# Reordering of the weight preparation and the Vector engine's setup work in the CIN tower kernel

A Trainium2 kernel in raw Bass, reviewed for correctness before it was run.

## The reference

~~~python
import numpy as np
import jax
import jax.numpy as jnp
def _softmax(x, axis=-1):
    return jax.nn.softmax(x, axis=axis)
def _gelu(x):
    return jax.nn.gelu(x, approximate=True)
def _silu(x):
    return jax.nn.silu(x)
def _sigmoid(x):
    return jax.nn.sigmoid(x)
def _layernorm(x, axis=-1, eps=1e-05):
    m = jnp.mean(x, axis=axis, keepdims=True)
    v = jnp.var(x, axis=axis, keepdims=True)
    return (x - m) / jnp.sqrt(v + eps)
def _scatter_add(tgt, idx, src, axis=0):
    return tgt.at[idx].add(src)
def _segment_sum(src, seg, n):
    return jax.ops.segment_sum(src, seg, n)
kernel_name = 'mk_dlrm_tower_d1_rec_r8_67a9bd'
def setup_inputs(seed: int=0):
    np.random.seed(seed)
    _w = jnp.asarray
    def _rec_inputs():
        import jax
        import jax.numpy as jnp
        _tk = jax.random.key(seed)
        dense_ctx = jax.random.normal(jax.random.fold_in(_tk, 190), (512, 16), jnp.float32)
        ids = jnp.stack([jax.random.randint(jax.random.fold_in(_tk, 200 + f), (512,), 0, v, jnp.int32) for f, v in enumerate([1250, 1000, 12500, 12500, 125000, 1000, 125000, 12500, 125000, 1000, 1250, 12500, 12500, 1000, 1000, 125000, 125000, 1250, 125000, 1000, 12500, 1250, 12500, 12500, 1250, 1000])], axis=1)
        tbl_0 = 0.05 * jax.random.normal(jax.random.fold_in(_tk, 500 + 0), (1250, 32), jnp.float32)
        tbl_1 = 0.05 * jax.random.normal(jax.random.fold_in(_tk, 500 + 1), (1000, 32), jnp.float32)
        tbl_2 = 0.05 * jax.random.normal(jax.random.fold_in(_tk, 500 + 2), (12500, 32), jnp.float32)
        tbl_3 = 0.05 * jax.random.normal(jax.random.fold_in(_tk, 500 + 3), (12500, 32), jnp.float32)
        tbl_4 = 0.05 * jax.random.normal(jax.random.fold_in(_tk, 500 + 4), (125000, 32), jnp.float32)
        tbl_5 = 0.05 * jax.random.normal(jax.random.fold_in(_tk, 500 + 5), (1000, 32), jnp.float32)
        tbl_6 = 0.05 * jax.random.normal(jax.random.fold_in(_tk, 500 + 6), (125000, 32), jnp.float32)
        tbl_7 = 0.05 * jax.random.normal(jax.random.fold_in(_tk, 500 + 7), (12500, 32), jnp.float32)
        tbl_8 = 0.05 * jax.random.normal(jax.random.fold_in(_tk, 500 + 8), (125000, 32), jnp.float32)
        tbl_9 = 0.05 * jax.random.normal(jax.random.fold_in(_tk, 500 + 9), (1000, 32), jnp.float32)
        tbl_10 = 0.05 * jax.random.normal(jax.random.fold_in(_tk, 500 + 10), (1250, 32), jnp.float32)
        tbl_11 = 0.05 * jax.random.normal(jax.random.fold_in(_tk, 500 + 11), (12500, 32), jnp.float32)
        tbl_12 = 0.05 * jax.random.normal(jax.random.fold_in(_tk, 500 + 12), (12500, 32), jnp.float32)
        tbl_13 = 0.05 * jax.random.normal(jax.random.fold_in(_tk, 500 + 13), (1000, 32), jnp.float32)
        tbl_14 = 0.05 * jax.random.normal(jax.random.fold_in(_tk, 500 + 14), (1000, 32), jnp.float32)
        tbl_15 = 0.05 * jax.random.normal(jax.random.fold_in(_tk, 500 + 15), (125000, 32), jnp.float32)
        tbl_16 = 0.05 * jax.random.normal(jax.random.fold_in(_tk, 500 + 16), (125000, 32), jnp.float32)
        tbl_17 = 0.05 * jax.random.normal(jax.random.fold_in(_tk, 500 + 17), (1250, 32), jnp.float32)
        tbl_18 = 0.05 * jax.random.normal(jax.random.fold_in(_tk, 500 + 18), (125000, 32), jnp.float32)
        tbl_19 = 0.05 * jax.random.normal(jax.random.fold_in(_tk, 500 + 19), (1000, 32), jnp.float32)
        tbl_20 = 0.05 * jax.random.normal(jax.random.fold_in(_tk, 500 + 20), (12500, 32), jnp.float32)
        tbl_21 = 0.05 * jax.random.normal(jax.random.fold_in(_tk, 500 + 21), (1250, 32), jnp.float32)
        tbl_22 = 0.05 * jax.random.normal(jax.random.fold_in(_tk, 500 + 22), (12500, 32), jnp.float32)
        tbl_23 = 0.05 * jax.random.normal(jax.random.fold_in(_tk, 500 + 23), (12500, 32), jnp.float32)
        tbl_24 = 0.05 * jax.random.normal(jax.random.fold_in(_tk, 500 + 24), (1250, 32), jnp.float32)
        tbl_25 = 0.05 * jax.random.normal(jax.random.fold_in(_tk, 500 + 25), (1000, 32), jnp.float32)
        _rk = jax.random.fold_in(_tk, 7)
        W_top1 = 0.0606339 * jax.random.normal(jax.random.fold_in(_tk, 801), (272, 512), jnp.float32)
        W_top2 = 0.0441942 * jax.random.normal(jax.random.fold_in(_tk, 802), (512, 256), jnp.float32)
        W_top3 = 0.0625 * jax.random.normal(jax.random.fold_in(_tk, 803), (256, 1), jnp.float32)
        b_top1 = jnp.zeros((512,), jnp.float32)
        b_top2 = jnp.zeros((256,), jnp.float32)
        return (dense_ctx, ids, tbl_0, tbl_1, tbl_2, tbl_3, tbl_4, tbl_5, tbl_6, tbl_7, tbl_8, tbl_9, tbl_10, tbl_11, tbl_12, tbl_13, tbl_14, tbl_15, tbl_16, tbl_17, tbl_18, tbl_19, tbl_20, tbl_21, tbl_22, tbl_23, tbl_24, tbl_25, W_top1, b_top1, W_top2, b_top2, W_top3)
    dense_ctx, ids, tbl_0, tbl_1, tbl_2, tbl_3, tbl_4, tbl_5, tbl_6, tbl_7, tbl_8, tbl_9, tbl_10, tbl_11, tbl_12, tbl_13, tbl_14, tbl_15, tbl_16, tbl_17, tbl_18, tbl_19, tbl_20, tbl_21, tbl_22, tbl_23, tbl_24, tbl_25, W_top1, b_top1, W_top2, b_top2, W_top3 = _rec_inputs()
    def _L0_rec_setup():
        import jax, jax.numpy as jnp
        import numpy as np
        M_FIELDS = 26
        H1 = 128
        H2 = 128
        BATCH = 256
        EMB_K = 32
        def _cin_layer(x_prev, x0, W, b):
            return jnp.einsum('bik,bjk,hij->bhk', x_prev, x0, W) + b[None, :, None]
        key = jax.random.key(seed)
        k0, k1, k2, k3, k4 = jax.random.split(key, 5)
        inputs = jax.random.normal(k0, (BATCH, M_FIELDS, EMB_K), dtype=jnp.float32)
        W1 = jax.random.normal(k1, (H1, M_FIELDS, M_FIELDS), dtype=jnp.float32) * 0.05
        b1 = jax.random.normal(k2, (H1,), dtype=jnp.float32) * 0.05
        W2 = jax.random.normal(k3, (H2, H1, M_FIELDS), dtype=jnp.float32) * 0.05
        b2 = jax.random.normal(k4, (H2,), dtype=jnp.float32) * 0.05
        return {'inputs': inputs, 'W1': W1, 'b1': b1, 'W2': W2, 'b2': b2}
    _L0_rec_all = _L0_rec_setup()
    _L0_rec_in = {k: v for k, v in _L0_rec_all.items() if k in ('W1', 'b1', 'W2', 'b2')}
    del _L0_rec_all
    return {'dense_ctx': dense_ctx, 'ids': ids, 'tbl_0': tbl_0, 'tbl_1': tbl_1, 'tbl_2': tbl_2, 'tbl_3': tbl_3, 'tbl_4': tbl_4, 'tbl_5': tbl_5, 'tbl_6': tbl_6, 'tbl_7': tbl_7, 'tbl_8': tbl_8, 'tbl_9': tbl_9, 'tbl_10': tbl_10, 'tbl_11': tbl_11, 'tbl_12': tbl_12, 'tbl_13': tbl_13, 'tbl_14': tbl_14, 'tbl_15': tbl_15, 'tbl_16': tbl_16, 'tbl_17': tbl_17, 'tbl_18': tbl_18, 'tbl_19': tbl_19, 'tbl_20': tbl_20, 'tbl_21': tbl_21, 'tbl_22': tbl_22, 'tbl_23': tbl_23, 'tbl_24': tbl_24, 'tbl_25': tbl_25, 'W_top1': W_top1, 'b_top1': b_top1, 'W_top2': W_top2, 'b_top2': b_top2, 'W_top3': W_top3, 'L0_rec_W1': _L0_rec_in['W1'], 'L0_rec_b1': _L0_rec_in['b1'], 'L0_rec_W2': _L0_rec_in['W2'], 'L0_rec_b2': _L0_rec_in['b2']}
def reference(dense_ctx, ids, tbl_0, tbl_1, tbl_2, tbl_3, tbl_4, tbl_5, tbl_6, tbl_7, tbl_8, tbl_9, tbl_10, tbl_11, tbl_12, tbl_13, tbl_14, tbl_15, tbl_16, tbl_17, tbl_18, tbl_19, tbl_20, tbl_21, tbl_22, tbl_23, tbl_24, tbl_25, W_top1, b_top1, W_top2, b_top2, W_top3, L0_rec_W1, L0_rec_b1, L0_rec_W2, L0_rec_b2):
    import jax
    import jax.numpy as jnp
    def _L0_rec_ref(inputs, W1, b1, W2, b2):
        import jax, jax.numpy as jnp
        import numpy as np
        M_FIELDS = 26
        H1 = 128
        H2 = 128
        BATCH = 256
        EMB_K = 32
        def _cin_layer(x_prev, x0, W, b):
            return jnp.einsum('bik,bjk,hij->bhk', x_prev, x0, W) + b[None, :, None]
        x1 = _cin_layer(inputs, inputs, W1, b1)
        x2 = _cin_layer(x1, inputs, W2, b2)
        res = jnp.concatenate([x1, x2], axis=1)
        return jnp.sum(res, axis=-1)
    e = jnp.stack([tbl_0[ids[:, 0]], tbl_1[ids[:, 1]], tbl_2[ids[:, 2]], tbl_3[ids[:, 3]], tbl_4[ids[:, 4]], tbl_5[ids[:, 5]], tbl_6[ids[:, 6]], tbl_7[ids[:, 7]], tbl_8[ids[:, 8]], tbl_9[ids[:, 9]], tbl_10[ids[:, 10]], tbl_11[ids[:, 11]], tbl_12[ids[:, 12]], tbl_13[ids[:, 13]], tbl_14[ids[:, 14]], tbl_15[ids[:, 15]], tbl_16[ids[:, 16]], tbl_17[ids[:, 17]], tbl_18[ids[:, 18]], tbl_19[ids[:, 19]], tbl_20[ids[:, 20]], tbl_21[ids[:, 21]], tbl_22[ids[:, 22]], tbl_23[ids[:, 23]], tbl_24[ids[:, 24]], tbl_25[ids[:, 25]]], axis=1)
    z = _L0_rec_ref(e, L0_rec_W1, L0_rec_b1, L0_rec_W2, L0_rec_b2)
    z = z.reshape(z.shape[0], -1)
    h = jnp.concatenate([z, dense_ctx], axis=1)
    h = jnp.maximum(h @ W_top1 + b_top1, 0.0)
    h = jnp.maximum(h @ W_top2 + b_top2, 0.0)
    y = h @ W_top3
    return y
_drawn_inputs = setup_inputs
def setup_inputs(seed=0):
    import zlib
    import numpy as np
    out = dict(_drawn_inputs(seed))
    spreads = {'b_top1': (0.0, 2.0), 'b_top2': (0.0, 0.8)}
    factors = {'tbl_0': 8.0,
     'tbl_1': 8.0,
     'tbl_2': 8.0,
     'tbl_3': 8.0,
     'tbl_4': 8.0,
     'tbl_5': 8.0,
     'tbl_6': 8.0,
     'tbl_7': 8.0,
     'tbl_8': 8.0,
     'tbl_9': 8.0,
     'tbl_10': 8.0,
     'tbl_11': 8.0,
     'tbl_12': 8.0,
     'tbl_13': 8.0,
     'tbl_14': 8.0,
     'tbl_15': 8.0,
     'tbl_16': 8.0,
     'tbl_17': 8.0,
     'tbl_18': 8.0,
     'tbl_19': 8.0,
     'tbl_20': 8.0,
     'tbl_21': 7.843,
     'tbl_22': 8.0,
     'tbl_23': 8.0,
     'tbl_24': 8.0,
     'tbl_25': 8.0,
     'L0_rec_W1': 7.989,
     'L0_rec_W2': 4.2,
     'dense_ctx': 5.94}
    for name, (base, spread) in spreads.items():
        noise = np.random.default_rng([zlib.crc32(name.encode()), seed]).standard_normal(out[name].shape)
        drawn = base * np.exp(spread * noise) if base else spread * noise
        out[name] = jnp.asarray(drawn.astype(out[name].dtype))
    for name, factor in factors.items():
        out[name] = (out[name] * factor).astype(out[name].dtype)
    return out
~~~

## The kernel before

This version passed the check below.

~~~python
import concourse.bass as bass
from concourse import mybir
from contextlib import ExitStack
def dlrm_cin_tower(nc, x, out):
    fp32 = mybir.dt.float32
    i32 = mybir.dt.int32
    ALU = mybir.AluOpType
    ACT = mybir.ActivationFunctionType
    P = 128
    B, F = x["ids"].shape
    K = x["tbl_0"].shape[1]
    H = x["L0_rec_W1"].shape[0]
    DC = x["dense_ctx"].shape[1]
    O1 = x["W_top2"].shape[0]
    O2 = x["W_top3"].shape[0]
    T = B // P
    Q = P // K
    NG = P // Q
    HF = F // 2
    OFF = HF * (HF - 1) // 2
    NP = HF + OFF
    ONE = OFF
    EF = NP + 1
    MA = EF + F
    PB = MA
    NS = MA + NP
    DB = NP + 1
    DX = DB + NP
    ND = DX + HF * HF
    GP = 4
    NB = NG // GP
    RING = 4
    JG = -(-F // 4)
    W_AT_ONCE = 4
    C1, C2 = O1 // P, O2 // P
    PARTS = [0, HF, F - 6, F - 2, F]
    NPART = len(PARTS) - 1
    MC = HF - HF // 2
    def off(n):
        return OFF - n * (n + 1) // 2
    def run(n, half):
        return off(n), OFF - off(n) + 1 - half + n + 1
    def moved_to(n, half):
        return (MA, NP)[half] if n == 0 else 0
    ROWS = (NP + 1, NP)
    TALL = (MA + run(0, 0)[1], NP + run(0, 1)[1])
    SQ = (ONE + 1, OFF)
    COLS = HF + MC
    ctx = ExitStack()
    with ctx:
        def sb(name, shape, dt=fp32):
            return ctx.enter_context(nc.sbuf_tensor(name, shape, dt))
        def sem(name):
            return ctx.enter_context(nc.semaphore(name))
        idx = sb("idx", [P, T, F], i32)
        E = sb("E", [P, T, F, K])
        late = sb("late", [P, NS * NG + 2 * JG * P + 2 * (2 + C1 + C2) * P])
        taken = [0]
        def part(n):
            taken[0] += n * P
            return late[:, taken[0] - n * P:taken[0]].rearrange("p (n b) -> p n b", b=P)
        D = late[:, 0:F * ND].rearrange("p (j n) -> p j n", n=ND)
        PT1 = late[:, 0:NS * NG].rearrange("p (s g) -> p s g", g=NG)
        taken[0] = NS * NG
        PT = [sb("PT0", [P, NS, NG]), PT1]
        BD = [sb(f"BD{i}", [P, NG, Q * F]) for i in range(2)]
        CA = [sb(f"CA{i}", [P, F, P]) for i in range(2)]
        CB = [sb(f"CB{i}", [P, F, P]) for i in range(2)]
        G4 = [part(JG) for i in range(2)]
        w1 = sb("w1", [H, F, F])
        w2 = CA[1][:, :, :].rearrange("p a b -> p (a b)").rearrange("p (m j) -> p m j", j=F)
        w2T = CB[1]
        VP = []
        for rows in TALL:
            at = sum(v.shape[1] * v.shape[2] for v in VP)
            VP.append(CA[1][:, :, :].rearrange("p a b -> p (a b)")[:, at:at + HF * rows].rearrange(
                "p (j n) -> p j n", n=rows))
        PS = CB[1][:, :, :].rearrange("p a b -> p (a b)")[:, 0:HF ** 3].rearrange("p (j y x) -> p j y x", y=HF, x=HF)
        S = sb("S", [H, ND])
        V = [sb("VA", [TALL[0], COLS, H]), sb("VB", [TALL[1], COLS, H])]
        W1G = sb("W1G", [4 * F, JG, H])
        ident = sb("ident", [P, P])
        wt1 = sb("wt1", [P, 2, O1])
        wt1d = sb("wt1d", [DC, O1])
        wt2 = sb("wt2", [P, C1, O2])
        wt3 = sb("wt3", [P, C2])
        bt1 = sb("bt1", [P, C1])
        bt2 = sb("bt2", [P, C2])
        b12 = sb("b12", [P, 2])
        b12k = sb("b12k", [P, 2])
        dn = sb("dn", [P, T, DC])
        dT = sb("dT", [DC, T, P])
        z = [part(2) for i in range(2)]
        h1 = [part(C1) for i in range(2)]
        h2 = [part(C2) for i in range(2)]
        y = sb("y", [1, T, P])
        bank = [ctx.enter_context(nc.psum_tensor(f"bank{i}", [P, 512], fp32)) for i in range(8)]
        ids_in, w1_in, w2_in, b12_in, b1_in = sem("ids_in"), sem("w1_in"), sem("w2_in"), sem("b12_in"), sem("b1_in")
        top_in, dn_in = sem("top_in"), sem("dn_in")
        gathered = [[sem(f"gathered{t}_{p}") for p in range(len(PARTS) - 1)] for t in range(T)]
        ident_zero, ident_ok = sem("ident_zero"), sem("ident_ok")
        b12k_ok = sem("b12k_ok")
        s_ready = sem("s_ready")
        bd_zero = sem("bd_zero")
        prep_ps = sem("prep_ps")
        prep_sb = sem("prep_sb")
        cross_ok = sem("cross_ok")
        inner_ok = sem("inner_ok")
        chain = sem("chain")
        e_ok = sem("e_ok")
        bd_ok = sem("bd_ok")
        pair_ok = sem("pair_ok")
        c_ps = sem("c_ps")
        c_sb = sem("c_sb")
        g_in = [sem(f"g_in{i}") for i in range(2)]
        m_in = [[sem(f"m_in{h}_{i}") for i in range(2)] for h in range(2)]
        f_done = sem("f_done")
        z_ok = sem("z_ok")
        l1_ps, l1_ok = sem("l1_ps"), sem("l1_ok")
        l2_ps, l2_ok = sem("l2_ps"), sem("l2_ok")
        l3_ps, y_ok, y_out = sem("l3_ps"), sem("y_ok"), sem("y_out")
        prep = ([("w2T", j) for j in range(0, F, W_AT_ONCE)] + [("d", 0)] + [("D", j) for j in range(F)]
                + [("w1", s) for s in range(0, JG, W_AT_ONCE)])
        late_cross = [(h, c) for h in range(2) for c in range(0, HF, W_AT_ONCE)]
        late_inner = [(h, c) for h in range(2) for c in list(range(HF, COLS - 1, W_AT_ONCE)) + [COLS - 1]]
        N_CROSS = len(prep) + len(late_cross)
        N_ALL = N_CROSS + len(late_inner)
        N_W2T = -(-F // W_AT_ONCE)
        UNITS = 2 * NB
        MOVES = HF // 2
        def prep_bank(n):
            return bank[4 + n % RING] if n < N_CROSS else bank[6 + n % 2]
        def prep_free(n):
            return n - (RING if n < N_CROSS else 2) + 1
        def late_cols(c):
            return min(W_AT_ONCE, (HF if c < HF else COLS - 1 if c < COLS - 1 else COLS) - c)
        def late_rows(h, c):
            return TALL[h] if c == COLS - 1 else ROWS[h]
        def g_rows(s):
            return min(4, F - 4 * s)
        block = ctx.enter_context(nc.Block())
        @block.sync
        def _(sp):
            sp.dma_start(idx[:, :, :], x["ids"].rearrange("(t p) f -> p t f", p=P)).then_inc(ids_in, 16)
            sp.dma_start(w2[:, :, :], x["L0_rec_W2"][:, :, :]).then_inc(w2_in, 16)
            sp.dma_start(w1[:, :, :], x["L0_rec_W1"][:, :, :]).then_inc(w1_in, 16)
            b1c = x["L0_rec_b1"].rearrange("(h o) -> h o", o=1)
            b2c = x["L0_rec_b2"].rearrange("(h o) -> h o", o=1)
            sp.dma_start(S[:, ONE:ONE + 1], b1c).then_inc(b1_in, 16)
            sp.dma_start(b12[:, 0:1], b1c).then_inc(b12_in, 16)
            sp.dma_start(b12[:, 1:2], b2c).then_inc(b12_in, 16)
            sp.dma_start(dn[:, :, :], x["dense_ctx"].rearrange("(t p) c -> p t c", p=P)).then_inc(dn_in, 16)
            sp.dma_start(wt1[:, :, :], x["W_top1"][0:2 * P, :].rearrange("(c p) o -> p c o", p=P)).then_inc(top_in, 16)
            sp.dma_start(wt1d[:, :], x["W_top1"][2 * P:, :]).then_inc(top_in, 16)
            sp.dma_start(wt2[:, :, :], x["W_top2"].rearrange("(p c) o -> p c o", c=C1)).then_inc(top_in, 16)
            sp.dma_start(wt3[:, :], x["W_top3"].rearrange("(p c) o -> p (c o)", c=C2)).then_inc(top_in, 16)
            sp.dma_start(bt1[:, :], x["b_top1"].rearrange("(p c) -> p c", c=C1)).then_inc(top_in, 16)
            sp.dma_start(bt2[:, :], x["b_top2"].rearrange("(p c) -> p c", c=C2)).then_inc(top_in, 16)
            for t in range(T):
                C = (CA[t % 2], CB[t % 2])
                for half in range(2):
                    sp.wait_ge(c_sb, UNITS * t + NB * (half + 1))
                    for n in range(MOVES):
                        r0, k = run(n, half)
                        r1, c = moved_to(n, half), half * HF
                        sp.dma_start(C[half][r1:r1 + k, c + HF - 1 - n, :],
                                     C[half][r0:r0 + k, c + n, :]).then_inc(m_in[half][t % 2], 16)
                    if half:
                        continue
                    if t == 0:
                        sp.wait_ge(prep_ps, N_ALL)
                    if t >= 2:
                        sp.wait_ge(f_done, t - 1)
                    for q in range(4):
                        n = len(range(q, F, 4))
                        sp.dma_start(G4[t % 2][q * F:(q + 1) * F, 0:n, :],
                                     CA[t % 2][EF:EF + F, q::4, :]).then_inc(g_in[t % 2], 16)
            sp.wait_ge(y_ok, T)
            sp.dma_start(out.rearrange("b o -> o b"), y[:, :, :].rearrange("o t p -> o (t p)")).then_inc(y_out, 16)
            sp.wait_ge(y_out, 16)
        @block.gpsimd
        def _(pool):
            nc.gpsimd.memset(ident[:, :], 0.0).then_inc(ident_zero, 1)
            pool.wait_ge(ident_zero, 1)
            nc.gpsimd.affine_select(out=ident[:, :], in_=ident[:, :], compare_op=ALU.not_equal, fill=1.0, base=0,
                                    pattern=[[-1, P]], channel_multiplier=1).then_inc(ident_ok, 1)
            pool.wait_ge(ids_in, 16)
            for t in range(T):
                for p, (lo, hi) in enumerate(zip(PARTS, PARTS[1:])):
                    for f in range(lo, hi):
                        pool.indirect_dma_start(
                            out=E[:, t, f, :], out_offset=None, in_=x[f"tbl_{f}"][:, :],
                            in_offset=bass.IndirectOffsetOnAxis(ap=idx[:, t, f:f + 1], axis=0),
                        ).then_inc(gathered[t][p], 16)
        @block.vector
        def _(dve):
            links = [0]
            def link(ins):
                links[0] += 1
                ins.then_inc(chain, 1)
                dve.wait_ge(chain, links[0])
            for i in range(2):
                last = nc.vector.memset(BD[i][:, :, :], 0.0)
            last.then_inc(bd_zero, 1)
            dve.wait_ge(w1_in, 16)
            wf = w1[:, :, :].rearrange("p i j -> p (i j)")
            for half, base, sq in ((0, 0, SQ[0]), (HF, DB, DB + SQ[1])):
                d0 = half * (F + 1)
                nc.vector.tensor_copy(S[:, sq:sq + HF], wf[:, d0:d0 + (HF - 1) * (F + 1) + 1:F + 1])
                for n in range(1, HF):
                    nc.vector.tensor_tensor(S[:, base + off(n):base + off(n) + n], w1[:, half:half + n, half + n],
                                            w1[:, half + n, half:half + n], ALU.add)
            nc.vector.tensor_tensor(S[:, DX:].rearrange("p (a b) -> p a b", b=HF), w1[:, 0:HF, HF:],
                                    w1[:, HF:, 0:HF].rearrange("p b a -> p a b"), ALU.add).then_inc(s_ready, 1)
            dve.wait_ge(b12_in, 32)
            nc.vector.tensor_scalar(b12k[:, :], b12[:, :], float(K), None, ALU.mult).then_inc(b12k_ok, 1)
            def pairs(t):
                buf = PT[t % 2]
                if t == 1:
                    dve.wait_ge(prep_ps, N_ALL)
                if t >= 2:
                    dve.wait_ge(c_ps, UNITS * (t - 1))
                if t < 2:
                    nc.vector.memset(buf[:, ONE, :], 1.0)
                for p, (lo, hi) in enumerate(zip(PARTS, PARTS[1:])):
                    dve.wait_ge(gathered[t][p], 16 * (hi - lo))
                    nc.vector.transpose(buf[:, EF + lo:EF + hi, :].rearrange("p f g -> p (f g)"),
                                        E[:, t, lo:hi, :].rearrange("p f k -> p (f k)")).then_inc(e_ok, 1)
                    dve.wait_ge(e_ok, t * NPART + p + 1)
                    first, base = (EF, 0) if hi <= HF else (EF + HF, PB)
                    a, b = (lo, hi) if hi <= HF else (lo - HF, hi - HF)
                    e = buf[:, first:first + HF, :]
                    sq = base + SQ[base > 0]
                    last = nc.vector.tensor_tensor(buf[:, sq + a:sq + b, :], e[:, a:b, :], e[:, a:b, :], ALU.mult)
                    for n in range(max(a, 1), b):
                        last = nc.vector.tensor_tensor(buf[:, base + off(n):base + off(n) + n, :], e[:, 0:n, :],
                                                       e[:, n:n + 1, :].to_broadcast([P, n, NG]), ALU.mult)
                    last.then_inc(pair_ok, 1)
            Df = D[:, :, :].rearrange("p j n -> p (j n)")
            def add_cross():
                dve.wait_ge(prep_sb, len(prep))
                X = D[:, :, DX:].rearrange("p j (a b) -> p j a b", b=HF)
                sa, sb_ = SQ[0], DB + SQ[1]
                last = None
                for n in range(HF):
                    nc.vector.tensor_tensor(D[:, HF:, sa + n], D[:, HF:, sa + n], X[:, n, n, :], ALU.add)
                    nc.vector.tensor_tensor(D[:, 0:HF, sb_ + n], D[:, 0:HF, sb_ + n], X[:, HF + n, :, n], ALU.add)
                for order in range(2):
                    for n in range(1, HF):
                        a = D[:, HF:, off(n):off(n) + n]
                        b = D[:, 0:HF, DB + off(n):DB + off(n) + n]
                        xa, xb = ((X[:, 0:n, n, :].rearrange("p x b -> p b x"),
                                   X[:, HF:HF + n, :, n].rearrange("p x a -> p a x")),
                                  (X[:, n, 0:n, :].rearrange("p x b -> p b x"), X[:, HF + n, :, 0:n]))[order]
                        nc.vector.tensor_tensor(a, a, xa, ALU.add)
                        last = nc.vector.tensor_tensor(b, b, xb, ALU.add)
                    if order == 0:
                        link(last)
                last.then_inc(cross_ok, 1)
            def inner():
                for h, (j0, base) in enumerate(((0, 0), (HF, DB))):
                    link(nc.vector.memset(VP[h][:, :, :], 0.0))
                for h, (j0, base) in enumerate(((0, 0), (HF, DB))):
                    vp, sq = VP[h], SQ[h]
                    vf = vp.rearrange("p j n -> p (j n)")
                    for n in range(1, HF):
                        run_n = D[:, j0:j0 + n, base + off(n):base + off(n) + n]
                        last = nc.vector.tensor_tensor(PS[:, n, 0:n, 0:n], run_n, run_n.rearrange("p y x -> p x y"),
                                                       ALU.add)
                        nc.vector.tensor_tensor(vp[:, n, off(n):off(n) + n], D[:, j0 + n, base + off(n):base + off(n) + n],
                                                D[:, j0:j0 + n, base + sq + n], ALU.add)
                        first = j0 * ND + base + off(n)
                        nc.vector.tensor_tensor(vp[:, n, sq:sq + n], D[:, j0 + n, base + sq:base + sq + n],
                                                Df[:, first:first + (n - 1) * (ND + 1) + 1:ND + 1], ALU.add)
                    link(last)
                    for n in range(1, HF - 1):
                        nc.vector.tensor_tensor(vp[:, n + 1:, off(n):off(n) + n],
                                                D[:, j0 + n + 1:j0 + HF, base + off(n):base + off(n) + n],
                                                PS[:, n + 1:, n, 0:n], ALU.add)
                    first = j0 * ND + base + sq
                    last = nc.vector.tensor_copy(vf[:, sq::TALL[h] + 1][:, 0:HF],
                                                 Df[:, first:first + (HF - 1) * (ND + 1) + 1:ND + 1])
                    if h == 0:
                        last = nc.vector.tensor_copy(vp[:, :, ONE], D[:, 0:HF, ONE])
                    link(last)
                    for n in range(MOVES):
                        r0, k = run(n, h)
                        r1 = moved_to(n, h)
                        last = nc.vector.tensor_copy(vp[:, HF - 1 - n, r1:r1 + k], vp[:, n, r0:r0 + k])
                last.then_inc(inner_ok, 1)
            add_cross()
            pairs(0)
            inner()
            for t in range(1, T):
                pairs(t)
        @block.scalar
        def _(act):
            def empty(plan, first):
                for n, (kind, j) in enumerate(plan, first):
                    act.wait_ge(prep_ps, n + 1)
                    src = prep_bank(n)
                    if kind == "d":
                        dst, src = dT[:, :, :], src[0:DC, 0:T * P].rearrange("c (t p) -> c t p", p=P)
                    elif kind == "D":
                        dst, src = D[:, j, :], src[:, 0:ND]
                    else:
                        full = {"w2T": w2T, "w1": W1G}[kind]
                        m = min(W_AT_ONCE, full.shape[1] - j)
                        dst = full[:, j:j + m, :]
                        src = src[0:full.shape[0], 0:m * P].rearrange("p (j h) -> p j h", h=H)
                    nc.scalar.copy(dst, src).then_inc(prep_sb, 1)
            def empty_late(plan, first):
                for n, (h, c) in enumerate(plan, first):
                    act.wait_ge(prep_ps, n + 1)
                    m, rows = late_cols(c), late_rows(h, c)
                    nc.scalar.copy(V[h][0:rows, c:c + m, :], prep_bank(n)[0:rows, 0:m * P].rearrange(
                        "p (j h) -> p j h", h=H)).then_inc(prep_sb, 1)
            def block_diagonal(t):
                act.wait_ge(e_ok, NPART * (t + 1))
                if t == 0:
                    act.wait_ge(bd_zero, 1)
                if t >= 2:
                    act.wait_ge(c_ps, UNITS * (t - 1))
                for q in range(Q):
                    rows = slice(q * K, (q + 1) * K)
                    last = nc.scalar.copy(BD[t % 2][rows, :, q * F:(q + 1) * F],
                                          PT[t % 2][rows, EF:EF + F, :].rearrange("p f g -> p g f"))
                last.then_inc(bd_ok, 1)
            def moments(t):
                if t >= 2:
                    act.wait_ge(f_done, t - 1)
                for n in range(UNITS):
                    u = UNITS * t + n
                    act.wait_ge(c_ps, u + 1)
                    C, rows = ((CA, MA), (CB, NP))[n // NB]
                    g0 = (n % NB) * GP
                    dst = C[t % 2][0:rows, :, :].rearrange("s j (q g) -> s g q j", q=Q)[:, g0:g0 + GP, :, :]
                    src = bank[u % RING][0:rows, 0:GP * Q * F].rearrange("s (g q j) -> s g q j", g=GP, q=Q)
                    nc.scalar.copy(dst, src).then_inc(c_sb, 1)
            def z_out(t):
                act.wait_ge(f_done, t + 1)
                if t == 0:
                    act.wait_ge(b12k_ok, 1)
                if t >= 2:
                    act.wait_ge(l1_ps, t - 1)
                zb = bank[4 + t % 2]
                nc.scalar.activation(z[t % 2][:, 0, :], zb[:, P:2 * P], ACT.Identity, bias=b12k[:, 0:1])
                nc.scalar.activation(z[t % 2][:, 1, :], zb[:, 0:P], ACT.Identity, bias=b12k[:, 1:2]).then_inc(z_ok, 1)
            def relu(dst, src, bias, n):
                for c in range(n):
                    last = nc.scalar.activation(dst[:, c, :], src[:, c * P:(c + 1) * P], ACT.Relu,
                                                bias=bias[:, c:c + 1])
                return last
            def l1_out(t):
                act.wait_ge(l1_ps, t + 1)
                if t == 0:
                    act.wait_ge(top_in, 16 * 6)
                if t >= 2:
                    act.wait_ge(l2_ps, t - 1)
                relu(h1[t % 2], bank[6], bt1, C1).then_inc(l1_ok, 1)
            def l2_out(t):
                act.wait_ge(l2_ps, t + 1)
                if t >= 2:
                    act.wait_ge(l3_ps, t - 1)
                relu(h2[t % 2], bank[7], bt2, C2).then_inc(l2_ok, 1)
            def l3_out(t):
                act.wait_ge(l3_ps, t + 1)
                nc.scalar.copy(y[:, t, :], bank[7][0:1, 2 * P:3 * P]).then_inc(y_ok, 1)
            empty(prep, 0)
            block_diagonal(0)
            moments(0)
            empty_late(late_cross, len(prep))
            empty_late(late_inner, N_CROSS)
            for t in range(1, T):
                block_diagonal(t)
                z_out(t - 1)
                moments(t)
                l1_out(t - 1)
                l2_out(t - 1)
                l3_out(t - 1)
            z_out(T - 1)
            l1_out(T - 1)
            l2_out(T - 1)
            l3_out(T - 1)
        @block.tensor
        def _(pe):
            def fill(plan, first):
                for n, (kind, j) in enumerate(plan, first):
                    if n >= RING:
                        pe.wait_ge(prep_sb, n - RING + 1)
                    ps = prep_bank(n)
                    if kind == "w2T":
                        for i in range(j, min(j + W_AT_ONCE, F)):
                            last = nc.tensor.transpose(ps[:, (i - j) * P:(i - j + 1) * P], w2[:, :, i], ident[:, :])
                    elif kind == "d":
                        pe.wait_ge(dn_in, 16)
                        for t in range(T):
                            last = nc.tensor.transpose(ps[0:DC, t * P:(t + 1) * P], dn[:, t, :], ident[:, :])
                    elif kind == "D":
                        if j == 0:
                            pe.wait_ge(prep_sb, N_W2T)
                            pe.wait_ge(s_ready, 1)
                            pe.wait_ge(b1_in, 16)
                        last = nc.tensor.matmul(ps[:, 0:ND], w2T[:, j, :], S[:, :], start=True, stop=True)
                    elif kind == "w1":
                        for s in range(j, min(j + W_AT_ONCE, JG)):
                            k = g_rows(s) * F
                            src = w1[:, :, :].rearrange("h i j -> h (i j)")[:, 4 * s * F:4 * s * F + k]
                            last = nc.tensor.transpose(ps[0:k, (s - j) * P:(s - j + 1) * P], src, ident[:, :])
                    last.then_inc(prep_ps, 1)
            def fill_late(plan, first):
                for n, (h, c) in enumerate(plan, first):
                    pe.wait_ge(prep_sb, prep_free(n))
                    rows = late_rows(h, c)
                    for i in range(late_cols(c)):
                        if c < HF:
                            src = D[:, (1 - h) * HF + c + i, h * DB:h * DB + rows]
                        else:
                            src = VP[h][:, c + i - HF + HF - MC, 0:rows]
                        last = nc.tensor.transpose(prep_bank(n)[0:rows, i * P:(i + 1) * P], src, ident[:, :])
                    last.then_inc(prep_ps, 1)
            def moments(t):
                pe.wait_ge(pair_ok, NPART * t + 1)
                pe.wait_ge(bd_ok, t + 1)
                for n in range(UNITS):
                    u = UNITS * t + n
                    if n == NB:
                        pe.wait_ge(pair_ok, NPART * (t + 1))
                    if u >= RING:
                        pe.wait_ge(c_sb, u - RING + 1)
                    lo, m = ((0, MA), (PB, NP))[n // NB]
                    for i in range(GP):
                        g = (n % NB) * GP + i
                        last = nc.tensor.matmul(bank[u % RING][0:m, i * Q * F:(i + 1) * Q * F],
                                                PT[t % 2][:, lo:lo + m, g], BD[t % 2][:, g, :], start=True, stop=True)
                    last.then_inc(c_ps, 1)
            def final_cross(t, h):
                pe.wait_ge(c_sb, UNITS * t + NB * (h + 1))
                if h == 0 and t == 0:
                    pe.wait_ge(prep_sb, N_CROSS)
                if h == 0 and t >= 2:
                    pe.wait_ge(z_ok, t - 1)
                for j in range(HF):
                    nc.tensor.matmul(bank[4 + t % 2][:, 0:P], V[h][0:ROWS[h], j, :],
                                     (CA, CB)[h][t % 2][0:ROWS[h], (1 - h) * HF + j, :],
                                     start=(h == 0 and j == 0), stop=False)
            def final_inner(t, h):
                pe.wait_ge(m_in[h][t % 2], 16 * MOVES * (t // 2 + 1))
                if h == 0 and t == 0:
                    pe.wait_ge(prep_sb, N_ALL)
                for j in range(MC):
                    rows = TALL[h] if j == MC - 1 else ROWS[h]
                    nc.tensor.matmul(bank[4 + t % 2][:, 0:P], V[h][0:rows, HF + j, :],
                                     (CA, CB)[h][t % 2][0:rows, h * HF + HF - MC + j, :],
                                     start=False, stop=(h == 1 and j == MC - 1))
            def final_g(t):
                pe.wait_ge(g_in[t % 2], 64 * (t // 2 + 1))
                for s in range(JG):
                    k = g_rows(s) * F
                    last = nc.tensor.matmul(bank[4 + t % 2][:, P:2 * P], W1G[0:k, s, :], G4[t % 2][0:k, s, :],
                                            start=(s == 0), stop=(s == JG - 1))
                last.then_inc(f_done, 1)
            def layer1(t):
                pe.wait_ge(z_ok, t + 1)
                if t == 0:
                    pe.wait_ge(top_in, 16 * 6)
                if t >= 1:
                    pe.wait_ge(l1_ok, t)
                for c in range(C1):
                    dst = bank[6][:, c * P:(c + 1) * P]
                    for i in range(2):
                        nc.tensor.matmul(dst, wt1[:, i, c::C1], z[t % 2][:, i, :], start=(i == 0), stop=False)
                    last = nc.tensor.matmul(dst, wt1d[:, c::C1], dT[:, t, :], start=False, stop=True)
                last.then_inc(l1_ps, 1)
            def layer2(t):
                pe.wait_ge(l1_ok, t + 1)
                if t >= 1:
                    pe.wait_ge(l2_ok, t)
                for c in range(C2):
                    for i in range(C1):
                        last = nc.tensor.matmul(bank[7][:, c * P:(c + 1) * P], wt2[:, i, c::C2], h1[t % 2][:, i, :],
                                                start=(i == 0), stop=(i == C1 - 1))
                last.then_inc(l2_ps, 1)
            def layer3(t):
                pe.wait_ge(l2_ok, t + 1)
                if t >= 1:
                    pe.wait_ge(y_ok, t)
                for i in range(C2):
                    last = nc.tensor.matmul(bank[7][0:1, 2 * P:3 * P], wt3[:, i:i + 1], h2[t % 2][:, i, :],
                                            start=(i == 0), stop=(i == C2 - 1))
                last.then_inc(l3_ps, 1)
            pe.wait_ge(ident_ok, 1)
            pe.wait_ge(w2_in, 16)
            pe.wait_ge(w1_in, 16)
            fill(prep, 0)
            moments(0)
            pe.wait_ge(cross_ok, 1)
            fill_late(late_cross, len(prep))
            final_cross(0, 0)
            final_cross(0, 1)
            pe.wait_ge(inner_ok, 1)
            fill_late(late_inner, N_CROSS)
            final_inner(0, 0)
            final_inner(0, 1)
            final_g(0)
            for t in range(1, T):
                moments(t)
                layer1(t - 1)
                final_cross(t, 0)
                final_cross(t, 1)
                layer2(t - 1)
                final_inner(t, 0)
                final_inner(t, 1)
                layer3(t - 1)
                final_g(t)
            layer1(T - 1)
            layer2(T - 1)
            layer3(T - 1)
def kernel(**inputs):
    import numpy as _np
    import concourse.bacc as _bacc
    from concourse import mybir as _mybir
    from concourse.bass_utils import run_bass_kernel_spmd as _run
    nc = _bacc.Bacc("TRN2", target_bir_lowering=False, num_devices=1)
    arrays, args = {}, {}
    for name in inputs:
        a = _np.ascontiguousarray(inputs[name])
        arrays[f"in_{name}_dram"] = a
        args[name] = nc.dram_tensor(f"in_{name}_dram", a.shape, _mybir.dt.from_np(a.dtype), kind="ExternalInput").ap()
    rows = inputs["ids"].shape[0]
    out = nc.dram_tensor("out_0_dram", (rows, 1), _mybir.dt.float32, kind="ExternalOutput").ap()
    dlrm_cin_tower(nc, args, out)
    r = _run(nc, [arrays], core_ids=[0])
    return r.results[0]["out_0_dram"]
~~~

## The change

The change aims to shorten the start of the kernel. The `W1` transposes and the dense-context transpose run first, while the larger `W2` load is still arriving, and the Tensor engine waits for `w2_in` only where it needs it. On the Vector engine the first tile's pair products move ahead of the cross-term folding. Twenty-six small square-term adds become two strided ones, and the zero fill of `VP` shrinks to the columns that are later transposed.

~~~diff
--- before.py
+++ after.py
@@ -118,15 +118,14 @@
         z_ok = sem("z_ok")
         l1_ps, l1_ok = sem("l1_ps"), sem("l1_ok")
         l2_ps, l2_ok = sem("l2_ps"), sem("l2_ok")
         l3_ps, y_ok, y_out = sem("l3_ps"), sem("y_ok"), sem("y_out")
-        prep = ([("w2T", j) for j in range(0, F, W_AT_ONCE)] + [("d", 0)] + [("D", j) for j in range(F)]
-                + [("w1", s) for s in range(0, JG, W_AT_ONCE)])
+        prep = ([("w1", s) for s in range(0, JG, W_AT_ONCE)] + [("d", 0)] + [("w2T", j) for j in range(0, F, W_AT_ONCE)] + [("D", j) for j in range(F)])
         late_cross = [(h, c) for h in range(2) for c in range(0, HF, W_AT_ONCE)]
         late_inner = [(h, c) for h in range(2) for c in list(range(HF, COLS - 1, W_AT_ONCE)) + [COLS - 1]]
         N_CROSS = len(prep) + len(late_cross)
         N_ALL = N_CROSS + len(late_inner)
-        N_W2T = -(-F // W_AT_ONCE)
+        N_W2T = len(prep) - F
         UNITS = 2 * NB
         MOVES = HF // 2
         def prep_bank(n):
             return bank[4 + n % RING] if n < N_CROSS else bank[6 + n % 2]
@@ -141,10 +140,10 @@
         block = ctx.enter_context(nc.Block())
         @block.sync
         def _(sp):
             sp.dma_start(idx[:, :, :], x["ids"].rearrange("(t p) f -> p t f", p=P)).then_inc(ids_in, 16)
+            sp.dma_start(w1[:, :, :], x["L0_rec_W1"][:, :, :]).then_inc(w1_in, 16)
             sp.dma_start(w2[:, :, :], x["L0_rec_W2"][:, :, :]).then_inc(w2_in, 16)
-            sp.dma_start(w1[:, :, :], x["L0_rec_W1"][:, :, :]).then_inc(w1_in, 16)
             b1c = x["L0_rec_b1"].rearrange("(h o) -> h o", o=1)
             b2c = x["L0_rec_b2"].rearrange("(h o) -> h o", o=1)
             sp.dma_start(S[:, ONE:ONE + 1], b1c).then_inc(b1_in, 16)
             sp.dma_start(b12[:, 0:1], b1c).then_inc(b12_in, 16)
@@ -241,11 +240,14 @@
                 dve.wait_ge(prep_sb, len(prep))
                 X = D[:, :, DX:].rearrange("p j (a b) -> p j a b", b=HF)
                 sa, sb_ = SQ[0], DB + SQ[1]
                 last = None
-                for n in range(HF):
-                    nc.vector.tensor_tensor(D[:, HF:, sa + n], D[:, HF:, sa + n], X[:, n, n, :], ALU.add)
-                    nc.vector.tensor_tensor(D[:, 0:HF, sb_ + n], D[:, 0:HF, sb_ + n], X[:, HF + n, :, n], ALU.add)
+                a, b = D[:, HF:, sa:sa + HF], D[:, 0:HF, sb_:sb_ + HF]
+                xa = Df[:, DX:DX + HF * (ND + HF)].rearrange("p (n w) -> p n w", w=ND + HF)[:, :, 0:HF]
+                at = HF * ND + DX
+                xb = late[:, at:at + HF * (ND + 1)].rearrange("p (n w) -> p n w", w=ND + 1)[:, :, 0:HF * HF:HF]
+                nc.vector.tensor_tensor(a, a, xa.rearrange("p n b -> p b n"), ALU.add)
+                nc.vector.tensor_tensor(b, b, xb.rearrange("p n a -> p a n"), ALU.add)
                 for order in range(2):
                     for n in range(1, HF):
                         a = D[:, HF:, off(n):off(n) + n]
                         b = D[:, 0:HF, DB + off(n):DB + off(n) + n]
@@ -258,9 +260,9 @@
                         link(last)
                 last.then_inc(cross_ok, 1)
             def inner():
                 for h, (j0, base) in enumerate(((0, 0), (HF, DB))):
-                    link(nc.vector.memset(VP[h][:, :, :], 0.0))
+                    link(nc.vector.memset(VP[h][:, HF - MC:, :], 0.0))
                 for h, (j0, base) in enumerate(((0, 0), (HF, DB))):
                     vp, sq = VP[h], SQ[h]
                     vf = vp.rearrange("p j n -> p (j n)")
                     for n in range(1, HF):
@@ -287,10 +289,10 @@
                         r0, k = run(n, h)
                         r1 = moved_to(n, h)
                         last = nc.vector.tensor_copy(vp[:, HF - 1 - n, r1:r1 + k], vp[:, n, r0:r0 + k])
                 last.then_inc(inner_ok, 1)
+            pairs(0)
             add_cross()
-            pairs(0)
             inner()
             for t in range(1, T):
                 pairs(t)
         @block.scalar
@@ -389,8 +391,9 @@
                     if n >= RING:
                         pe.wait_ge(prep_sb, n - RING + 1)
                     ps = prep_bank(n)
                     if kind == "w2T":
+                        pe.wait_ge(w2_in, 16)
                         for i in range(j, min(j + W_AT_ONCE, F)):
                             last = nc.tensor.transpose(ps[:, (i - j) * P:(i - j + 1) * P], w2[:, :, i], ident[:, :])
                     elif kind == "d":
                         pe.wait_ge(dn_in, 16)
@@ -489,9 +492,8 @@
                     last = nc.tensor.matmul(bank[7][0:1, 2 * P:3 * P], wt3[:, i:i + 1], h2[t % 2][:, i, :],
                                             start=(i == 0), stop=(i == C2 - 1))
                 last.then_inc(l3_ps, 1)
             pe.wait_ge(ident_ok, 1)
-            pe.wait_ge(w2_in, 16)
             pe.wait_ge(w1_in, 16)
             fill(prep, 0)
             moments(0)
             pe.wait_ge(cross_ok, 1)
~~~

## The check

The check is the build for the chip, then a run in the instruction-level simulator with its race detector on. The run must end, and the outputs must be finite and agree with the reference within bounds. The ways it can end:

A. it passes
B. a data race: two accesses to the same memory (SBUF, PSUM or DRAM) that nothing orders, a PSUM bank conflict among them
C. a semaphore race: a wait that different increments can meet, or an increment or clear that is not ordered with a wait and can change what the wait sees
D. deadlock or hang: instructions wait on each other for ever, whether the build finds the cycle, the simulator stops, or the run times out
E. NaN or inf turns up in an output or on the way
F. wrong values: finite, but they differ from the reference by more than the check allows
G. a read of memory that was never written or still holds another tile's data, or an access out of bounds
H. the build refuses the kernel: no space, an operand or instruction that the hardware rules do not allow, or a check of the builder such as low-precision accumulation
I. the chip stops the program with an error

## The review, before the run

**Prep plan and semaphore counts.** The new `prep` has 2 `w1` entries, 1 `d`, 7 `w2T` and 26 `D`, which is 36 as before. `N_CROSS` (44), `N_ALL` (50) and the late bank assignments therefore do not move. `N_W2T = len(prep) - F` is 10, which is the number of evacuations before the first `D`. `pe.wait_ge(prep_sb, N_W2T)` can be met and covers all of `w2T`. `w2_in` is now awaited before every `w2T` group, and `w1_in` before everything. Safe.

**Vector order.** `pairs(0)` touches only `E` and `PT[0]`, and `PT[0]` does not alias `late`. It needs only the gathers. `s_ready` is raised before it, so the `D` matmuls still proceed. `add_cross` still waits for `prep_sb` 36. On the Tensor engine `moments(0)` precedes `wait_ge(cross_ok, 1)`, and nothing in `pairs(0)` depends on later Tensor work. No cycle.

**Folded square adds.** `xa` addresses DX + n·365 + b, which equals n·352 + DX + n·13 + b, the old `X[:, n, n, :]`. `xb` addresses 4759 + n·353 + 13a, the old `X[:, HF + n, :, n]`. Its largest index is 4759 + 4236 + 156 = 9151, the last element of `D`. The enclosing slice ends at 9348, inside `late` (10528). Both transposed views match the [13, 13] outputs. The outputs (columns 79–91 and 170–182) are disjoint from the inputs (183 and up) and from the `off(n)` runs, so no new same-engine read-after-write appears.

**Smaller memset.** `late_inner` reads `VP` columns 6 to 12 only, and those are still zeroed. Columns 0 to 5 are read only through `vp[:, n, r0:r0 + k]`. That run holds pair rows `off(n)`..77, `ONE` for half 0, and squares up to `sq + n`, all written before the `link(last)`. Stale `w2` data elsewhere in those columns is never used. The overlay on `CA[1]`/`CB[1]` stays ordered by `prep_sb` 36.

**PSUM contents in the moved `w1` evacuation.** This place deserves the least trust. Group s = 6 has `g_rows(6)` = 2, so k = 52, and the transpose writes only `ps[0:52, 256:384]`. The Scalar engine evacuates the whole entry with `src[0:full.shape[0], 0:m * P]`, which is `[0:104, 0:384]`. Rows 52–103 of columns 256–383 are not produced by this entry.

Before the change this entry was n = 35 in `bank[7]`. The `D` matmul n = 31 had written columns 0–351 on all 128 partitions, and `w2T` entry n = 3 had written all 512 columns. The surplus rows held finite leftovers.

Now the entry is n = 1 in `bank[5]`, and nothing has written that bank. Entry n = 0 uses `bank[4]`, and `moments` uses banks 0–3 and comes later. The `nc.scalar.copy` therefore reads 52 × 128 words of PSUM that were never written, which are NaN in the simulator, and, if the read is let through, puts them into `W1G[52:104, 6, :]`.

`final_g` uses `W1G[0:k, s, :]` with k = 52, so the NaNs never reach a sum and the output would be numerically right. The run can still stop at the copy itself, because the read is illegal under a simulator that polices unwritten memory. No wait closes this.

**Other early entries.** n = 0 fills 104 rows by 512 columns. `d` fills 16 rows by 512. `w2T` and `D` fill all 128 partitions of what is copied. Only n = 1 is short.

**Banks and races.** The ring of four with `prep_sb >= n - 3` is kept. `W1G` and `dT` are written earlier and read much later, behind `prep_sb` `N_ALL`. `G4` still overwrites `D` only after `prep_ps` 50. No new conflict was found.

Chances: A 0.17, B 0.03, C 0.01, D 0.02, E 0.24, F 0.02, G 0.49, H 0.01, I 0.01.

Forecast: G.

## The result

The version read memory that it had not written, or went out of bounds.

~~~text
RuntimeError: Attempt to read data for psum tensor bank5 (id: 6) accessed memory that's partially uninitialized
~~~

## The repair

A later version passed the same check. Against the failing version:

~~~diff
--- before.py
+++ after.py
@@ -101,7 +101,6 @@
         ident_zero, ident_ok = sem("ident_zero"), sem("ident_ok")
         b12k_ok = sem("b12k_ok")
         s_ready = sem("s_ready")
-        bd_zero = sem("bd_zero")
         prep_ps = sem("prep_ps")
         prep_sb = sem("prep_sb")
         cross_ok = sem("cross_ok")
@@ -119,7 +118,8 @@
         l1_ps, l1_ok = sem("l1_ps"), sem("l1_ok")
         l2_ps, l2_ok = sem("l2_ps"), sem("l2_ok")
         l3_ps, y_ok, y_out = sem("l3_ps"), sem("y_ok"), sem("y_out")
-        prep = ([("w1", s) for s in range(0, JG, W_AT_ONCE)] + [("d", 0)] + [("w2T", j) for j in range(0, F, W_AT_ONCE)] + [("D", j) for j in range(F)])
+        W1_SLOTS = list(range(0, JG - 1, W_AT_ONCE)) + [JG - 1]
+        prep = ([("w1", s) for s in W1_SLOTS] + [("d", 0)] + [("w2T", j) for j in range(0, F, W_AT_ONCE)] + [("D", j) for j in range(F)])
         late_cross = [(h, c) for h in range(2) for c in range(0, HF, W_AT_ONCE)]
         late_inner = [(h, c) for h in range(2) for c in list(range(HF, COLS - 1, W_AT_ONCE)) + [COLS - 1]]
         N_CROSS = len(prep) + len(late_cross)
@@ -131,6 +131,8 @@
             return bank[4 + n % RING] if n < N_CROSS else bank[6 + n % 2]
         def prep_free(n):
             return n - (RING if n < N_CROSS else 2) + 1
+        def w1_slots(s):
+            return 1 if s == JG - 1 else min(W_AT_ONCE, JG - 1 - s)
         def late_cols(c):
             return min(W_AT_ONCE, (HF if c < HF else COLS - 1 if c < COLS - 1 else COLS) - c)
         def late_rows(h, c):
@@ -164,16 +166,14 @@
                         r1, c = moved_to(n, half), half * HF
                         sp.dma_start(C[half][r1:r1 + k, c + HF - 1 - n, :],
                                      C[half][r0:r0 + k, c + n, :]).then_inc(m_in[half][t % 2], 16)
-                    if half:
-                        continue
-                    if t == 0:
-                        sp.wait_ge(prep_ps, N_ALL)
-                    if t >= 2:
-                        sp.wait_ge(f_done, t - 1)
-                    for q in range(4):
-                        n = len(range(q, F, 4))
-                        sp.dma_start(G4[t % 2][q * F:(q + 1) * F, 0:n, :],
-                                     CA[t % 2][EF:EF + F, q::4, :]).then_inc(g_in[t % 2], 16)
+                if t == 0:
+                    sp.wait_ge(prep_ps, N_ALL)
+                if t >= 2:
+                    sp.wait_ge(f_done, t - 1)
+                for q in range(4):
+                    n = len(range(q, F, 4))
+                    sp.dma_start(G4[t % 2][q * F:(q + 1) * F, 0:n, :],
+                                 CA[t % 2][EF:EF + F, q::4, :]).then_inc(g_in[t % 2], 16)
             sp.wait_ge(y_ok, T)
             sp.dma_start(out.rearrange("b o -> o b"), y[:, :, :].rearrange("o t p -> o (t p)")).then_inc(y_out, 16)
             sp.wait_ge(y_out, 16)
@@ -199,8 +199,7 @@
                 ins.then_inc(chain, 1)
                 dve.wait_ge(chain, links[0])
             for i in range(2):
-                last = nc.vector.memset(BD[i][:, :, :], 0.0)
-            last.then_inc(bd_zero, 1)
+                nc.vector.memset(BD[i][:, :, :], 0.0)
             dve.wait_ge(w1_in, 16)
             wf = w1[:, :, :].rearrange("p i j -> p (i j)")
             for half, base, sq in ((0, 0, SQ[0]), (HF, DB, DB + SQ[1])):
@@ -226,6 +225,12 @@
                     nc.vector.transpose(buf[:, EF + lo:EF + hi, :].rearrange("p f g -> p (f g)"),
                                         E[:, t, lo:hi, :].rearrange("p f k -> p (f k)")).then_inc(e_ok, 1)
                     dve.wait_ge(e_ok, t * NPART + p + 1)
+                    for q in range(Q):
+                        rows = slice(q * K, (q + 1) * K)
+                        last = nc.vector.tensor_copy(BD[t % 2][rows, :, q * F + lo:q * F + hi],
+                                                     buf[rows, EF + lo:EF + hi, :].rearrange("p f g -> p g f"))
+                    if hi == F:
+                        last.then_inc(bd_ok, 1)
                     first, base = (EF, 0) if hi <= HF else (EF + HF, PB)
                     a, b = (lo, hi) if hi <= HF else (lo - HF, hi - HF)
                     e = buf[:, first:first + HF, :]
@@ -305,11 +310,12 @@
                         dst, src = dT[:, :, :], src[0:DC, 0:T * P].rearrange("c (t p) -> c t p", p=P)
                     elif kind == "D":
                         dst, src = D[:, j, :], src[:, 0:ND]
+                    elif kind == "w1":
+                        m, rows = w1_slots(j), g_rows(j) * F
+                        dst, src = W1G[0:rows, j:j + m, :], src[0:rows, 0:m * P].rearrange("p (j h) -> p j h", h=H)
                     else:
-                        full = {"w2T": w2T, "w1": W1G}[kind]
-                        m = min(W_AT_ONCE, full.shape[1] - j)
-                        dst = full[:, j:j + m, :]
-                        src = src[0:full.shape[0], 0:m * P].rearrange("p (j h) -> p j h", h=H)
+                        m = min(W_AT_ONCE, F - j)
+                        dst, src = w2T[:, j:j + m, :], src[:, 0:m * P].rearrange("p (j h) -> p j h", h=H)
                     nc.scalar.copy(dst, src).then_inc(prep_sb, 1)
             def empty_late(plan, first):
                 for n, (h, c) in enumerate(plan, first):
@@ -317,17 +323,6 @@
                     m, rows = late_cols(c), late_rows(h, c)
                     nc.scalar.copy(V[h][0:rows, c:c + m, :], prep_bank(n)[0:rows, 0:m * P].rearrange(
                         "p (j h) -> p j h", h=H)).then_inc(prep_sb, 1)
-            def block_diagonal(t):
-                act.wait_ge(e_ok, NPART * (t + 1))
-                if t == 0:
-                    act.wait_ge(bd_zero, 1)
-                if t >= 2:
-                    act.wait_ge(c_ps, UNITS * (t - 1))
-                for q in range(Q):
-                    rows = slice(q * K, (q + 1) * K)
-                    last = nc.scalar.copy(BD[t % 2][rows, :, q * F:(q + 1) * F],
-                                          PT[t % 2][rows, EF:EF + F, :].rearrange("p f g -> p g f"))
-                last.then_inc(bd_ok, 1)
             def moments(t):
                 if t >= 2:
                     act.wait_ge(f_done, t - 1)
@@ -369,12 +364,10 @@
                 act.wait_ge(l3_ps, t + 1)
                 nc.scalar.copy(y[:, t, :], bank[7][0:1, 2 * P:3 * P]).then_inc(y_ok, 1)
             empty(prep, 0)
-            block_diagonal(0)
             moments(0)
             empty_late(late_cross, len(prep))
             empty_late(late_inner, N_CROSS)
             for t in range(1, T):
-                block_diagonal(t)
                 z_out(t - 1)
                 moments(t)
                 l1_out(t - 1)
@@ -406,7 +399,7 @@
                             pe.wait_ge(b1_in, 16)
                         last = nc.tensor.matmul(ps[:, 0:ND], w2T[:, j, :], S[:, :], start=True, stop=True)
                     elif kind == "w1":
-                        for s in range(j, min(j + W_AT_ONCE, JG)):
+                        for s in range(j, j + w1_slots(j)):
                             k = g_rows(s) * F
                             src = w1[:, :, :].rearrange("h i j -> h (i j)")[:, 4 * s * F:4 * s * F + k]
                             last = nc.tensor.transpose(ps[0:k, (s - j) * P:(s - j + 1) * P], src, ident[:, :])
~~~

## Which parts matter

Each of these was run through the same check:

- only the part of the repair at lines 122 to 134 (from `prep = ([("w1", s) for s in range(0, JG, W_AT_ONCE)] + [("d", 0)] + [(`) of the failing version: read memory that it had not written, or went out of bounds, as before
- only the part of the repair at lines 167 to 203 (from `if half:`) of the failing version: read memory that it had not written, or went out of bounds, as before
- the repair without its part at lines 104 to 104 (from `bd_zero = sem("bd_zero")`) of the failing version: passed the check
- the repair without its part at lines 229 to 312 (from `first, base = (EF, 0) if hi <= HF else (EF + HF, PB)`) of the failing version: read memory that it had not written, or went out of bounds, as before

## Why

**The fault.** `JG` is 7, so `("w1", s) for s in range(0, JG, W_AT_ONCE)` gives two entries, s = 0 and s = 4. The change moves them to the front of `prep`, as n = 0 and n = 1. `prep_bank(n)` returns `bank[4 + n % RING]`, so n = 1 uses `bank[5]`.

For n = 1 the Tensor engine transposes groups 4, 5 and 6. `g_rows` gives 4, 4 and 2 rows, so k is 104, 104 and 52. The last transpose writes `ps[0:52, 256:384]`.

The Scalar engine then copies `src[0:full.shape[0], 0:m * P]`, with `full` = `W1G` (104 partitions) and m = 3. It reads 104 × 384 words, of which 52 × 128 (rows 52 to 103, columns 256 to 383) have no writer.

At that moment nothing else has written `bank[5]`. Entry n = 0 is in `bank[4]`, the next entry in `bank[5]` is n = 5, and `moments` uses banks 0 to 3. This matches the tool: `psum tensor bank5 (id: 6) accessed memory that's partially uninitialized`.

The oversized copy was already in the passing version. There the entry was n = 35 in `bank[7]`. The `w2T` entry n = 3 had written all those rows and columns, and several `D` entries had rewritten the columns up to 351, so the copy read old but initialised words. The reorder took that cover away.

**What the repair does.** The evacuation now copies what the fill produced: `m, rows = w1_slots(j), g_rows(j) * F`, then `W1G[0:rows, j:j + m, :]`. `W1_SLOTS` is [0, 4, 6], and `w1_slots` gives 4, 2 and 1. The short group therefore has its own entry and is copied with 52 rows. `prep` grows to 37 entries, and `N_W2T`, `N_CROSS` and `N_ALL` follow because they are computed from it.

This is a cure. Rows 52 to 103 of `W1G[:, 6, :]` are now left unwritten, and `final_g` reads only `W1G[0:k, s, :]` with k = 52 there.

**What the partial runs show.** Lines 122 to 134 alone fail as before. With the old fill and evacuation, the entry at s = 4 still handles three groups and copies 104 rows of each.

The repair without lines 229 to 312 also fails as before, so that part is needed. It holds the new evacuation. In that run the fill of the s = 4 entry stops after two groups while the old copy still takes three.

That part also holds the Vector copies into `BD`. The runs do not separate the two, but `BD` does not touch `bank[5]`, so by the code the evacuation is the cure.

**What has nothing to do with it.** Lines 167 to 203 alone (the later `G4` transfers and the dropped `bd_zero` increment) fail as before. Removing the `bd_zero` declaration is unneeded, since the repair without it passed. Moving the block-diagonal copies from Scalar to Vector is a separate change.

The folded square adds, the smaller `VP` memset and the early `pairs(0)` remain in the version that passed.

**Not settled.** No run isolates the new evacuation and the fill loop bound. By the code, the old bound with the new evacuation would only transpose group 6 twice (not run). Keeping two entries and copying group 6 separately with 52 rows, with one `prep_sb` increment after both copies, should also remove this read (not run).

## On a chip

By the code, the surplus words land in `W1G[52:104, 6, :]`, which no matmul reads, so the output should not change and only the checker objects. The Trainium skill's PSUM page says data there persists from earlier kernels and reads as 0.0 in a fresh process, so the copy would pick up leftovers or zeros; nothing was run on a chip.

## The review in hindsight

The review named the fault and chose the right letter. The deciding step was to compare the extent of the fill with that of the copy in the moved entry: "the transpose writes only `ps[0:52, 256:384]`" against `[0:104, 0:384]`.

It then asked what had made the same lines legal before. The old entry was n = 35 in `bank[7]`, covered by the `w2T` entry n = 3 and by the `D` entries, while the new one is n = 1 in an untouched `bank[5]`. The bank in the tool's message is the one it computed.

It also kept two questions apart: whether the stray words reach the output, and whether the read itself is allowed. It closed the first with k = 52 in `final_g`. On the second it called the read illegal under a simulator that polices unwritten memory, said that the run "can still stop at the copy itself", and forecast G.

Of the parts it called safe, the `N_W2T` formula, the folded adds, the smaller memset and `pairs(0)` ahead of `add_cross` stayed in the version that passed. The count values each rose by one there because of the extra `w1` entry.

## What to carry to other kernels

When work is moved earlier in a rotation over PSUM banks, compare for each moved entry the rows and columns its fill writes with those its evacuation reads. Give the short last group particular attention. A copy wider than its fill can pass for as long as earlier entries have written the rest of the bank, and fail once it becomes the bank's first use. Size the evacuation from the same row and slot counts as the fill.
